# A change to a kernel

A Trainium2 kernel in Tile for eight cores. Each change is traced through the code before it is run; then its result is given, and at the end why.

## The inputs

From the reference program:

~~~python
kernel_name = 'mk_adaln_d1_jaxref_r8_6d157e'
~~~

The reference program's inputs, by name, type and shape, before any split over the cores:

~~~text
L0_attn_x: bfloat16 [2, 1024, 128]
L0_attn_Wk: bfloat16 [128, 128]
L0_attn_Wq: bfloat16 [128, 128]
L0_attn_Wv: bfloat16 [128, 128]
L0_attn_Wo: bfloat16 [128, 128]
L0_attn_bo: bfloat16 [128]
L0_attn_kln_w: bfloat16 [8]
L0_attn_kln_b: bfloat16 [8]
L0_attn_qln_w: bfloat16 [8]
L0_attn_qln_b: bfloat16 [8]
L0_ffn_router_w: bfloat16 [128, 8]
L0_ffn_w1: bfloat16 [8, 128, 512]
L0_ffn_b1: bfloat16 [8, 512]
L0_ffn_w2: bfloat16 [8, 512, 128]
L0_ffn_b2: bfloat16 [8, 128]
L0_c: bfloat16 [2, 128]
L0_wmod: bfloat16 [128, 768]
~~~

## The kernel

This version passes the check below.

~~~python
import numpy as np
import ml_dtypes
import concourse.bass as bass
import concourse.tile as tile
from concourse import mybir
from concourse.kernels.custom_comms.mesh import tile_mesh_allgather_device
F32 = mybir.dt.float32
BF = mybir.dt.bfloat16
U32 = mybir.dt.uint32
ACT = mybir.ActivationFunctionType
OP = mybir.AluOpType
AX = mybir.AxisListType
ENG = mybir.EngineType
GROUPS = [list(range(8))]
P = 128
EPS = 1e-5
ACT_EXPERTS = ((5, 7), (0, 2, 4, 6))
def input_shard_spec():
    return {
        "L0_attn_x": ("core_a", None, None),
        "L0_c": ("core_a", None),
    }
def _const_table():
    p = np.arange(P)
    ident = np.eye(P)
    cen = ident - (p[:, None] // 8 == p[None, :] // 8) / 8.0
    blk8 = (p[:, None] // 8 == p[None, :] // 8) / 8.0
    strict = (p[:, None] < p[None, :]) * 1.0
    hm = (p[:, None] // 8 == np.arange(16)[None, :]) * 1.0
    io = np.broadcast_to(np.arange(8.0)[None, :], (P, 8))
    sel = np.array([[0.0 if q % 8 in s else 1.0 for s in ACT_EXPERTS] for q in p])
    return np.concatenate([ident, cen, blk8, strict, hm, io, sel], 1).astype(ml_dtypes.bfloat16)
def _core_table():
    out = np.zeros((8, P, P + 24))
    k = np.arange(P)
    m = np.arange(32)
    for pid in range(8):
        b, j = pid // 4, pid % 4
        out[pid, :32, :P] = np.where(k[None, :] <= 4 * m[:, None] + j, 0.0, -1.0e30)
        for r in range(8):
            rb, rj = r // 4, r % 4
            out[pid, :, P + r] = rb == b
            out[pid, :, P + 8 + r] = rb == b and rj <= j
            out[pid, :, P + 16 + r] = rb < b
    return out.astype(ml_dtypes.bfloat16)
def kernel(tc: tile.TileContext, ins: dict, outs: list) -> None:
    nc = tc.nc
    x = ins["L0_attn_x"]
    out = outs[0]
    pid = nc.partition_id()
    j = pid % 4
    ctab = nc.inline_tensor(_const_table(), name="ctab")
    ptab = nc.inline_tensor(_core_table(), name="ptab")
    with (
        tc.tile_pool(name="cst", bufs=1) as cst,
        tc.tile_pool(name="wk", bufs=2) as wk,
        tc.tile_pool(name="pp", bufs=4) as pp,
        tc.tile_pool(name="sc", bufs=2, space=bass.MemoryType.PSUM) as scp,
        tc.tile_pool(name="nd", bufs=1, space=bass.MemoryType.PSUM) as ndp,
        tc.tile_pool(name="mm", bufs=3, space=bass.MemoryType.PSUM) as mmp,
    ):
        xa = cst.tile([P, 8, P], BF, name="xa")
        x3 = x[0].rearrange("(k p) d -> p k d", p=P)
        cT = cst.tile([P, 1], BF, name="cT")
        ct = cst.tile([P, 4 * P + 26], BF, name="ct")
        wmod = cst.tile([P, 6 * P], BF, name="wmod")
        wkq = cst.tile([P, 2, P], BF, name="wkq")
        wv = cst.tile([P, P], BF, name="wv")
        nc.sync.dma_start(xa[:, 0:2, :], x3[:, 0:2, :])
        nc.scalar.dma_start(xa[:, 2:4, :], x3[:, 2:4, :])
        nc.scalar.dma_start(cT[:], ins["L0_c"][:, :].rearrange("a d -> d a"))
        nc.sync.dma_start(ct[:], ctab[:, :])
        nc.sync.dma_start(wmod[:, 0 : 2 * P], ins["L0_wmod"][:, 0 : 2 * P])
        nc.sync.dma_start(wkq[:, 0, :], ins["L0_attn_Wk"][:, :])
        nc.sync.dma_start(wkq[:, 1, :], ins["L0_attn_Wq"][:, :])
        nc.sync.dma_start(xa[:, 4:8, :], x3[:, 4:8, :])
        nc.sync.dma_start(wv[:], ins["L0_attn_Wv"][:, :])
        nc.sync.dma_start(wmod[:, 2 * P : 6 * P], ins["L0_wmod"][:, 2 * P : 6 * P])
        ident = ct[:, 0:P]
        cen = ct[:, P : 2 * P]
        blk8 = ct[:, 2 * P : 3 * P]
        strict = ct[:, 3 * P : 4 * P]
        hmask = ct[:, 4 * P : 4 * P + 16]
        eidx = ct[:, 4 * P + 16 : 4 * P + 24]
        esel = ct[:, 4 * P + 24 : 4 * P + 26]
        lnw = cst.tile([P, 4], BF, name="lnw")
        for i, n in enumerate(["L0_attn_kln_w", "L0_attn_qln_w", "L0_attn_qln_b"]):
            src = ins[n][:]
            nc.gpsimd.dma_start(
                lnw[:, i : i + 1],
                bass.AP(tensor=src.tensor, offset=src.offset, ap=[[0, 16], [1, 8], [1, 1]]),
            )
        pt = cst.tile([P, P + 24], BF, name="pt")
        nc.sync.dma_start(pt[:], ptab[bass.ds(pid, 1), :, :].rearrange("a p f -> (a p) f"))
        cmask = pt[:, 0:P]
        wo = cst.tile([P, P], BF, name="wo")
        nc.sync.dma_start(wo[:], ins["L0_attn_Wo"][:, :])
        bo = cst.tile([P, P], BF, name="bo")
        nc.sync.dma_start(bo[:], ins["L0_attn_bo"][:].partition_broadcast(P))
        xq = cst.tile([P, 2, P], BF, name="xq")
        nc.sync.dma_start(
            xq[:].unsqueeze(2),
            x[0].rearrange("(q p j) d -> p q j d", q=2, j=4)[:, :, bass.ds(j, 1), :],
        )
        rw = cst.tile([P, 8], BF, name="rw")
        nc.sync.dma_start(rw[:], ins["L0_ffn_router_w"][:, :])
        b1n = cst.tile([P, 512], BF, name="b1n")
        nc.gpsimd.memset(b1n[:], 0.0)
        nc.sync.dma_start(b1n[0:8, :], ins["L0_ffn_b1"][:, :])
        b2t = cst.tile([P, P], BF, name="b2t")
        nc.gpsimd.memset(b2t[:], 0.0)
        nc.sync.dma_start(b2t[0:8, :], ins["L0_ffn_b2"][:, :])
        w1 = cst.tile([P, 8, 512], BF, name="w1")
        w2 = cst.tile([P, 8, 4, P], BF, name="w2")
        for e in range(0, 8, 2):
            nc.sync.dma_start(w1[:, e : e + 2, :], ins["L0_ffn_w1"][e : e + 2].rearrange("e d f -> d e f"))
            nc.sync.dma_start(
                w2[:, e : e + 2], ins["L0_ffn_w2"][e : e + 2].rearrange("e (p t) d -> p e t d", t=4)
            )
        w1v = w1[:].rearrange("p e (f t) -> p e t f", t=4)
        order = tc.manual_schedule(engines={ENG.PE, ENG.Activation, ENG.DVE, ENG.Pool})
        order.__enter__()
        nc.scalar.preload_act_table_set("natural_log_exp_and_others")
        wz = cst.tile([P, P], BF, name="wz")
        nc.vector.memset(wz[:], 0.0)
        def warm(k):
            wp = mmp.tile([P, P], F32, tag="mm", name="wp")
            for _ in range(4 * k):
                nc.tensor.matmul(wp[:], wz[:], wz[:], start=True, stop=True)
        epsc = cst.tile([P, 1], F32, name="epsc")
        nc.vector.memset(epsc[:], EPS)
        nhalf = cst.tile([P, 4], F32, name="nhalf")
        nc.vector.memset(nhalf[:], -0.5)
        c01 = cst.tile([P, 2, 2], F32, name="c01")
        nc.vector.memset(c01[:, :, 0:1], 0.0)
        nc.vector.memset(c01[:, :, 1:2], 1.0)
        vx = cst.tile([P, 8, 16, 9], BF, name="vx")
        nc.vector.memset(vx[:, :, :, 8:9], 1.0)
        pbd = cst.tile([P, 3, 2, 8, P], BF, name="pbd")
        for i in range(3):
            nc.vector.memset(pbd[:, i, :, :, 0 : 32 * (i + 1)], 0.0)
        ones = cst.tile([P, P], BF, name="ones")
        nc.gpsimd.memset(ones[:], 1.0)
        hmx = cst.tile([P, 16, P], BF, name="hmx")
        for hh in range(2):
            nc.gpsimd.tensor_copy(
                hmx[:, 8 * hh : 8 * hh + 8], hmask[:, 8 * hh : 8 * hh + 8].unsqueeze(2).to_broadcast([P, 8, P])
            )
        qsc = cst.tile([P, 2], F32, name="qsc")
        kws = wk.tile([P, 1], F32, name="kws")
        nc.gpsimd.tensor_scalar(kws[:], lnw[:, 0:1], 8.0 ** -0.5, None, OP.mult)
        nc.gpsimd.tensor_tensor(qsc[:], lnw[:, 1:3], kws[:].to_broadcast([P, 2]), OP.mult)
        es = cst.tile([P, 2], F32, name="es")
        idf = cst.tile([P, P], F32, name="idf")
        nc.gpsimd.tensor_copy(es[:], esel)
        nc.gpsimd.tensor_copy(idf[:], ident)
        st = wk.tile([P, 8, 6], F32, name="st")
        mv = wk.tile([P, 8, 2], F32, name="mv")
        rs = wk.tile([P, 8], F32, name="rs")
        xn = cst.tile([P, 8, P], BF, name="xn")
        hT = cst.tile([P, 8, P], BF, name="hT")
        def ln_stats(hf):
            for kt in range(4 * hf, 4 * hf + 4):
                nc.vector.bn_stats(st[:, kt, :], xa[:, kt, :])
            for kt in range(4 * hf, 4 * hf + 4):
                nc.vector.bn_aggr(mv[:, kt, :], st[:, kt, :])
        def ln_rs(hf):
            ks = slice(4 * hf, 4 * hf + 4)
            nc.gpsimd.tensor_scalar(rs[:, ks], mv[:, ks, 1], EPS, None, OP.add)
            nc.gpsimd.tensor_tensor(rs[:, ks], rs[:, ks], nhalf[:], OP.pow)
        def ln_xn(eng, kt):
            eng.tensor_scalar(
                xn[:, kt, :], xa[:, kt, :], mv[:, kt, 0:1], rs[:, kt : kt + 1], OP.subtract, OP.mult
            )
        def ln_tp(kt, tp):
            nc.tensor.transpose(tp[:, kt % 4, :], xn[:, kt, :], ident)
        def ln_h(k0, k1, tp):
            nc.vector.tensor_scalar(
                hT[:, k0:k1, :], tp[:, k0 % 4 : k0 % 4 + k1 - k0, :], mc[:, 1:2], mc[:, 0:1], OP.mult, OP.add
            )
        se = wk.tile([P, 1], F32, name="se")
        sil = cst.tile([P, 1], BF, name="sil")
        mc = cst.tile([P, 4], F32, name="mc")
        def modulation(g):
            modc = mmp.tile([P, 2], F32, tag="mm", name="modc")
            for n in range(2):
                i = 3 * g + n
                nc.tensor.matmul(modc[:, n : n + 1], wmod[:, i * P : (i + 1) * P], sil[:], start=True, stop=True)
            nc.vector.tensor_tensor(mc[:, 2 * g : 2 * g + 2], modc[:], c01[:, 0, :], OP.add)
        gg = cst.tile([P, 2, P], F32, name="gg")
        wog = cst.tile([P, P], BF, name="wog")
        xqg = cst.tile([P, 2, P], F32, name="xqg")
        silb = cst.tile([P, P], BF, name="silb")
        grow = []
        def gates_mm():
            grow.append(mmp.tile([P, 2, P], F32, tag="mm", name="modr"))
            for g in range(2):
                nc.tensor.matmul(
                    grow[0][:, g, :], silb[:], wmod[:, (2 + 3 * g) * P : (3 + 3 * g) * P], start=True, stop=True
                )
        def gates():
            mr = wk.tile([P, 2, P], F32, name="mr")
            nc.vector.tensor_copy(mr[:], grow[0][:])
            for g in range(2):
                sg = wk.tile([P, P], F32, name="sg")
                ab = wk.tile([P, P], F32, name="ab")
                nc.gpsimd.tensor_scalar(sg[:], mr[:, g, :], 0.0, 2.0, OP.is_ge, OP.mult)
                nc.gpsimd.tensor_scalar(sg[:], sg[:], -1.0, None, OP.add)
                nc.gpsimd.tensor_tensor(ab[:], sg[:], mr[:, g, :], OP.mult)
                nc.gpsimd.tensor_scalar(ab[:], ab[:], 0.25, None, OP.max)
                nc.gpsimd.tensor_tensor(gg[:, g, :], sg[:], ab[:], OP.mult)
                if g == 0:
                    nc.gpsimd.tensor_tensor(wog[:], wo[:], gg[:, 0, :], OP.mult)
                    bog = wk.tile([P, P], F32, name="bog")
                    nc.gpsimd.tensor_tensor(bog[:], bo[:], gg[:, 0, :], OP.mult)
                    for qt in range(2):
                        nc.gpsimd.tensor_tensor(xqg[:, qt, :], xq[:, qt, :], bog[:], OP.add)
        wT = cst.tile([P, 2, P], BF, name="wT")
        wc = cst.tile([P, 2, P], BF, name="wc")
        kT = cst.tile([P, 8, P], BF, name="kT")
        qp = cst.tile([P, 2, P], BF, name="qp")
        qm = cst.tile([P, 2, 16, P], BF, name="qm")
        hTj = hT[:].rearrange("p k (m j) -> p k m j", j=4)
        class KProj:
            def __init__(self, k0, k1, pool, tag):
                self.k0, self.k1, self.n = k0, k1, (k1 - k0) * P
                self.pool, self.tag = pool, tag
            def mm(self):
                self.pt = self.pool.tile([P, 2, self.n], F32, tag=self.tag, name="kps")
                self.ps, self.vs = self.pt[:, 0, :], self.pt[:, 1, :]
                nc.tensor.matmul(
                    self.ps[:],
                    wc[:, 0, :],
                    hT[:, self.k0 : self.k1, :].rearrange("p a b -> p (a b)"),
                    start=True,
                    stop=True,
                )
            def sq(self):
                self.sqt = wk.tile([P, self.n], BF, tag="sq", name="sq")
                nc.scalar.activation(self.sqt[:], self.ps[:], ACT.Square)
            def var(self):
                nc.tensor.matmul(self.vs[:], blk8, self.sqt[:], start=True, stop=True)
            def ln(self):
                self.rk = wk.tile([P, self.n], F32, tag="rk", name="rk")
                nc.scalar.activation(self.rk[:], self.vs[:], ACT.Ln, bias=epsc[:])
            def exp(self):
                nc.scalar.activation(self.rk[:], self.rk[:], ACT.Exp, scale=-0.5)
            def mul(self):
                nc.vector.tensor_tensor(
                    kT[:, self.k0 : self.k1, :].rearrange("p a b -> p (a b)"), self.ps[:], self.rk[:], OP.mult
                )
        class QProj(KProj):
            def __init__(self, qt):
                KProj.__init__(self, 0, 1, mmp, "mm")
                self.qt = qt
            def mm(self):
                self.pt = mmp.tile([P, 2, P], F32, tag="mm", name="qps")
                self.ps, self.vs = self.pt[:, 0, :], self.pt[:, 1, :]
                nc.tensor.matmul(
                    self.ps[:].rearrange("p (a b c) -> p a b c", b=32, c=1),
                    wc[:, 1, :],
                    hTj[:, 4 * self.qt : 4 * self.qt + 4, :, bass.ds(j, 1)],
                    start=True,
                    stop=True,
                )
            def mul(self):
                self.qh = wk.tile([P, P], F32, name="qh")
                nc.vector.tensor_tensor(self.qh[:], self.ps[:], self.rk[:], OP.mult)
            def aff(self):
                nc.vector.tensor_scalar(qp[:, self.qt, :], self.qh[:], qsc[:, 0:1], qsc[:, 1:2], OP.mult, OP.add)
        def mask_q(qt, h0, h1, eng=nc.vector):
            eng.tensor_tensor(
                qm[:, qt, h0:h1, :],
                qp[:, qt, :].unsqueeze(1).to_broadcast([P, h1 - h0, P]),
                hmx[:, h0:h1, :],
                OP.mult,
            )
        class VProj:
            def __init__(self, hf):
                self.hf = hf
            def mm(self):
                pool, tag = (scp, "sc") if self.hf == 0 else (mmp, "mm")
                self.ps = pool.tile([P, 4, P], F32, tag=tag, name="vps")
                for kt in range(4):
                    nc.tensor.matmul(self.ps[:, kt, :], hT[:, 4 * self.hf + kt, :], wv[:], start=True, stop=True)
            def ev(self, act):
                k = 4 * self.hf
                o = vx[:, k : k + 4, :, 0:8].rearrange("p k h i -> p (k h) i")
                i = self.ps[:].rearrange("p k (h i) -> p (k h) i", i=8)
                if act:
                    nc.scalar.activation(o, i, ACT.Copy)
                else:
                    nc.vector.tensor_copy(o, i)
        nd = ndp.tile([P, 2, 16, 9], F32, name="nd")
        units = [(qt, hh, kt) for qt in range(2) for hh in range(2) for kt in range(4 * qt + 4)]
        spt = {}
        ppt = {}
        def scores(u, c):
            qt, hh, kt = units[u]
            m0 = max(0, 32 * (kt - 4 * qt))
            if u == 0:
                spt[u, c] = mmp.tile([P, 4, P], F32, tag="mm", name="s0")[:]
            elif c == 0:
                s = scp.tile([P, 8, P], F32, tag="sc", name="s")
                spt[u, 0], spt[u, 1] = s[:, 0:4], s[:, 4:8]
                spt[u] = s
            nc.tensor.matmul(
                spt[u, c][:, :, m0:P],
                kT[:, kt, :],
                qm[:, qt, 8 * hh + 4 * c : 8 * hh + 4 * c + 4, m0:P],
                start=True,
                stop=kt < 4 * qt,
                skip_group_check=True,
            )
            if kt >= 4 * qt:
                nc.tensor.matmul(
                    spt[u, c][:, :, m0 : m0 + 32],
                    cmask,
                    ident[:, 0:32].unsqueeze(1).to_broadcast([P, 4, 32]),
                    start=False,
                    stop=True,
                    skip_group_check=True,
                )
        def expo(u):
            qt, hh, kt = units[u]
            i = kt - 4 * qt
            m0 = max(0, 32 * i)
            if i <= 0:
                pb = pp.tile([P, 8, P], BF, tag="pb", name="pb")[:]
            else:
                pb = pbd[:, i - 1, hh]
            if u == 0:
                for c in range(2):
                    nc.scalar.activation(pb[:, 4 * c : 4 * c + 4, :], spt[u, c], ACT.Exp)
            else:
                nc.scalar.activation(pb[:, :, m0:P], spt.pop(u)[:, :, m0:P], ACT.Exp)
            ppt[u] = pb
        def av(u):
            qt, hh, kt = units[u]
            pb = ppt.pop(u)
            for h in range(8):
                nc.tensor.matmul(
                    nd[:, qt, 8 * hh + h, :],
                    pb[:, h, :],
                    vx[:, kt, 8 * hh + h, :],
                    start=(hh, kt, h) == (0, 0, 0),
                    stop=(hh, kt, h) == (1, 4 * qt + 3, 7),
                    skip_group_check=True,
                )
        x1 = cst.tile([P, 2, P], F32, name="x1")
        h2T = cst.tile([P, 2, P], BF, name="h2T")
        em = cst.tile([P, 2, 8], BF, name="em")
        em32 = cst.tile([P, 2, 8], F32, name="em32")
        emp = cst.tile([P, 2, P], BF, name="emp")
        nc.gpsimd.memset(emp[:], 0.0)
        gk = cst.tile([P, 2], F32, name="gk")
        acc = cst.tile([P, 2, P], F32, name="acc")
        class Post:
            def __init__(self, qt):
                self.qt = qt
            def norm(self):
                rd = wk.tile([P, 16], F32, name="rd")
                nc.vector.reciprocal(rd[:], nd[:, self.qt, :, 8])
                self.o = wk.tile([P, 16, 8], BF, name="o")
                nc.vector.tensor_tensor(
                    self.o[:], nd[:, self.qt, :, 0:8], rd[:].unsqueeze(2).to_broadcast([P, 16, 8]), OP.mult
                )
            def tr(self):
                otp = mmp.tile([P, P], BF, tag="mm", name="otp")
                nc.tensor.transpose(otp[:], self.o[:].rearrange("p h i -> p (h i)"), ident)
                self.oT = wk.tile([P, P], BF, name="oT")
                nc.vector.tensor_copy(self.oT[:], otp[:])
            def wo(self):
                op = mmp.tile([P, P], F32, tag="mm", name="op")
                nc.tensor.matmul(op[:], self.oT[:], wog[:], start=True, stop=True)
                xr = x1[:, self.qt, :]
                nc.vector.tensor_tensor(xr, op[:], xqg[:, self.qt, :], OP.add)
                s2 = wk.tile([P, 6], F32, name="s2")
                self.m2 = wk.tile([P, 2], F32, name="m2")
                nc.vector.bn_stats(s2[:], xr)
                nc.vector.bn_aggr(self.m2[:], s2[:])
            def ln(self):
                self.r2 = wk.tile([P, 1], F32, name="r2")
                nc.gpsimd.tensor_scalar(self.r2[:], self.m2[:, 1:2], EPS, None, OP.add)
                nc.gpsimd.tensor_tensor(self.r2[:], self.r2[:], nhalf[:, 0:1], OP.pow)
            def hn(self):
                self.h = wk.tile([P, P], BF, name="hn")
                nc.vector.tensor_scalar(
                    self.h[:], x1[:, self.qt, :], self.m2[:, 0:1], self.r2[:], OP.subtract, OP.mult
                )
            def tr2(self):
                tp = mmp.tile([P, P], BF, tag="mm", name="tp2")
                nc.tensor.transpose(tp[:], self.h[:], ident)
                nc.vector.tensor_scalar(h2T[:, self.qt, :], tp[:], mc[:, 3:4], mc[:, 2:3], OP.mult, OP.add)
        class Route:
            def __init__(self, qt):
                self.qt = qt
            def mm(self):
                self.lg = mmp.tile([P, 8], F32, tag="mm", name="lg")
                nc.tensor.matmul(self.lg[:], h2T[:, self.qt, :], rw[:], start=True, stop=True)
            def pick(self):
                qt = self.qt
                self.ls = wk.tile([P, 8], F32, name="ls")
                nc.vector.tensor_copy(self.ls[:], self.lg[:])
                mx = wk.tile([P, 8], F32, name="mx")
                nc.vector.max(mx[:], self.ls[:])
                ix = wk.tile([P, 8], U32, name="ix")
                nc.vector.max_index(ix[:], mx[:], self.ls[:])
                self.nmx = wk.tile([P, 1], F32, name="nmx")
                nc.vector.tensor_scalar(self.nmx[:], mx[:, 0:1], -1.0, None, OP.mult)
                ixf = wk.tile([P, 1], F32, name="ixf")
                nc.vector.tensor_copy(ixf[:], ix[:, 0:1])
                nc.vector.tensor_scalar(em[:, qt, :], eidx, ixf[:], None, OP.is_equal)
                nc.gpsimd.tensor_copy(emp[:, qt, 0:8], em[:, qt, :])
                nc.gpsimd.tensor_copy(em32[:, qt, :], em[:, qt, :])
            def gate(self):
                ex = wk.tile([P, 8], F32, name="ex")
                sm = wk.tile([P, 1], F32, name="sm")
                nc.scalar.activation(ex[:], self.ls[:], ACT.Exp, bias=self.nmx[:], accum_out=sm[:])
                nc.vector.reciprocal(gk[:, self.qt : self.qt + 1], sm[:])
            def bias(self):
                etp = mmp.tile([P, P], BF, tag="mm", name="etp")
                nc.tensor.transpose(etp[:], emp[:, self.qt, :], ident)
                self.eT = wk.tile([P, P], BF, name="eT")
                nc.vector.tensor_copy(self.eT[:], etp[:])
            def bias2(self):
                yb = mmp.tile([P, P], F32, tag="mm", name="yb")
                nc.tensor.matmul(yb[:], self.eT[:], cb[:, self.qt, :], start=True, stop=True)
                self.yb = wk.tile([P, P], F32, name="ybs")
                nc.scalar.activation(self.yb[:], yb[:], ACT.Copy)
        rk_in = cst.tile([P, 8, P], BF, name="rk_in")
        rk_row = cst.tile([P, 8, P], BF, name="rk_row")
        rk_all = cst.tile([P, 8, P], BF, name="rk_all")
        def rank_weights():
            def bc(k):
                return pt[:, P + 8 * k : P + 8 * k + 8].unsqueeze(2).to_broadcast([P, 8, P])
            on, ii = (t.unsqueeze(1).to_broadcast([P, 8, P]) for t in (strict, ident))
            nc.gpsimd.tensor_tensor(rk_in[:], on, bc(0), OP.mult)
            nc.gpsimd.tensor_tensor(rk_all[:], ii, bc(1), OP.mult)
            nc.gpsimd.tensor_tensor(rk_in[:], rk_in[:], rk_all[:], OP.add)
            nc.gpsimd.tensor_copy(rk_row[:], bc(0))
            nc.gpsimd.tensor_copy(rk_all[:], bc(2))
        b1t = cst.tile([P, 8, 4], BF, name="b1t")
        b1f = cst.tile([P, 8, 4], F32, name="b1f")
        nb1 = cst.tile([P, 8, 4], F32, name="nb1")
        cb = cst.tile([P, 2, P], BF, name="cb")
        bsb = cst.tile([P, P], F32, name="bsb")
        nc.gpsimd.memset(bsb[:], 0.0)
        def bias_in():
            btp0 = mmp.tile([P, 4, P], BF, tag="mm", name="btp0")
            for t in range(4):
                nc.tensor.transpose(btp0[:, t, :], b1n[:].rearrange("e (f t) -> e t f", t=4)[:, t, :], ident)
            nc.vector.tensor_copy(b1t[:].rearrange("p e t -> p t e"), btp0[:, :, 0:8])
            nc.gpsimd.tensor_scalar(nb1[:], b1t[:], -1.0, None, OP.mult)
            nc.gpsimd.tensor_copy(b1f[:], b1t[:])
        def bias_mid(k):
            bps = mmp.tile([P, 2], F32, tag="mm", name="bps")
            for e in (2 * k, 2 * k + 1):
                for f in range(4):
                    nc.tensor.matmul(
                        bps[:, e % 2 : e % 2 + 1], w2[:, e, f, :], b1t[:, e, f : f + 1], start=f == 0, stop=f == 3
                    )
            nc.vector.tensor_copy(bsb[:, 2 * k : 2 * k + 2], bps[:])
        def bias_out():
            btp = mmp.tile([P, P], F32, tag="mm", name="btp")
            nc.tensor.transpose(btp[:], bsb[:], idf[:])
            for qt in range(2):
                nc.vector.scalar_tensor_tensor(cb[:, qt, :], btp[:], es[:, qt : qt + 1], b2t[:], OP.mult, OP.add)
        hps = {}
        def moe_up(qt, e):
            act = e in ACT_EXPERTS[qt]
            pool, tag = (mmp, "mm") if qt == 0 and e < 5 else (scp, "sc")
            hp = pool.tile([P, 4, P], F32, tag=tag, name="hp")
            h1 = wk.tile([P, 4, P], BF, name="h1", bufs=4)
            for f in range(4):
                nc.tensor.matmul(hp[:, f, :], w1v[:, e, f, :], h2T[:, qt, :], start=True, stop=True)
            if act:
                for f in range(4):
                    nc.scalar.activation(h1[:, f, :], hp[:, f, :], ACT.Relu, bias=b1f[:, e, f : f + 1])
            else:
                nc.vector.tensor_tensor(
                    h1[:], hp[:], nb1[:, e, :].unsqueeze(2).to_broadcast([P, 4, P]), OP.max
                )
            hps[qt, e] = h1
        def moe_down(qt, e):
            h1 = hps.pop((qt, e))
            yp = mmp.tile([P, P], F32, tag="mm", name="yp")
            for f in range(4):
                nc.tensor.matmul(yp[:], h1[:, f, :], w2[:, e, f, :], start=f == 0, stop=f == 3)
            if e == 0:
                nc.vector.tensor_scalar(acc[:, qt, :], yp[:], em32[:, qt, e : e + 1], None, OP.mult)
            else:
                nc.vector.scalar_tensor_tensor(
                    acc[:, qt, :], yp[:], em32[:, qt, e : e + 1], acc[:, qt, :], OP.mult, OP.add
                )
        q0, q1 = QProj(0), QProj(1)
        ka, kb = KProj(0, 2, mmp, "mm"), KProj(2, 4, scp, "sc")
        kc, kd = KProj(4, 6, mmp, "mm"), KProj(6, 8, mmp, "mm")
        v0, v1 = VProj(0), VProj(1)
        warm(8)
        nc.scalar.activation(se[:], cT[:], ACT.Exp, scale=-1.0)
        ln_stats(0)
        ln_rs(0)
        nc.vector.tensor_scalar(se[:], se[:], 1.0, None, OP.add)
        nc.vector.reciprocal(se[:], se[:])
        nc.vector.tensor_tensor(sil[:], se[:], cT[:], OP.mult)
        ln_xn(nc.vector, 0)
        modulation(0)
        wtp = scp.tile([P, 2, P], BF, tag="sc", name="wtp")
        for a in range(2):
            nc.tensor.transpose(wtp[:, a, :], wkq[:, a, :], ident)
        nc.scalar.activation(wT[:], wtp[:], ACT.Copy)
        tpa = mmp.tile([P, 4, P], BF, tag="mm", name="tpa")
        tpb = mmp.tile([P, 4, P], BF, tag="mm", name="tpb")
        warm(1)
        ln_tp(0, tpa)
        ln_xn(nc.vector, 1)
        ln_tp(1, tpa)
        ln_xn(nc.vector, 2)
        wcp = scp.tile([P, 2, P], F32, tag="sc", name="wcp")
        for a in range(2):
            nc.tensor.matmul(wcp[:, a, :], wT[:, a, :], cen, start=True, stop=True)
        nc.scalar.activation(wc[:], wcp[:], ACT.Copy)
        ln_tp(2, tpb)
        ln_h(0, 2, tpa)
        ln_xn(nc.vector, 3)
        warm(1)
        ln_tp(3, tpb)
        ln_h(2, 4, tpb)
        nc.vector.tensor_copy(silb[:], sil[:].to_broadcast([P, P]))
        warm(1)
        ka.mm()
        q0.mm()
        kb.mm()
        v0.mm()
        ka.sq()
        q0.sq()
        ka.var()
        q0.var()
        warm(5)
        ln_stats(1)
        v0.ev(False)
        ka.ln()
        q0.ln()
        ka.exp()
        q0.exp()
        ln_rs(1)
        kb.sq()
        kb.var()
        warm(2)
        ka.mul()
        q0.mul()
        ln_xn(nc.vector, 4)
        q0.aff()
        ln_xn(nc.vector, 5)
        mask_q(0, 0, 4)
        mask_q(0, 4, 8)
        mask_q(0, 8, 16, nc.gpsimd)
        kb.ln()
        kb.exp()
        scores(0, 0)
        scores(0, 1)
        kb.mul()
        ln_xn(nc.vector, 6)
        ln_xn(nc.vector, 7)
        scores(1, 0)
        scores(1, 1)
        tp1 = mmp.tile([P, 4, P], BF, tag="mm", name="tp1")
        for kt in range(4, 8):
            ln_tp(kt, tp1)
        ln_h(4, 8, tp1)
        p0, p1, r0, r1 = Post(0), Post(1), Route(0), Route(1)
        todo = {
            0: [],
            1: [q1.mm],
            2: [q1.sq, q1.var],
            3: [q1.ln, q1.exp, q1.mul, q1.aff, gates_mm],
            4: [lambda: mask_q(1, 0, 8), gates, v1.mm, lambda: modulation(1)],
            5: [lambda: v1.ev(False), kc.mm, bias_in],
            6: [kc.sq, lambda: mask_q(1, 8, 16, nc.gpsimd), kd.mm],
            7: [kc.var, lambda: bias_mid(0)],
            8: [kc.ln, kc.exp, kc.mul, kd.sq, p0.norm, lambda: bias_mid(1)],
            9: [kd.var, p0.tr, lambda: bias_mid(2)],
            10: [kd.ln, kd.exp, kd.mul, p0.wo, p0.ln, lambda: bias_mid(3)],
            11: [p0.hn, bias_out],
            12: [p0.tr2],
            13: [r0.mm, r0.pick, rank_weights],
            15: [r0.bias],
            16: [r0.gate],
            17: [r0.bias2],
        }
        up_at = {13: 0, 14: 1, 16: 2, 17: 3, 19: 4}
        dn_at = {15: [0], 16: [1], 17: [2], 18: [3], 21: [4]}
        n = len(units)
        for u in range(n):
            if u >= 1 and u + 1 < n:
                scores(u + 1, 0)
                scores(u + 1, 1)
            expo(u)
            if u >= 1:
                av(u - 1)
            for f in todo.get(u, []):
                f()
            for e in dn_at.get(u, []):
                moe_down(0, e)
            if u in up_at:
                moe_up(0, up_at[u])
        moe_up(0, 5)
        av(n - 1)
        p1.norm()
        moe_up(0, 6)
        p1.tr()
        moe_down(0, 5)
        moe_up(0, 7)
        p1.wo()
        p1.ln()
        moe_down(0, 6)
        p1.hn()
        warm(2)
        p1.tr2()
        moe_down(0, 7)
        r1.mm()
        moe_up(1, 0)
        moe_up(1, 1)
        r1.pick()
        eall = cst.tile([P, 8, 16], BF, name="eall")
        tile_mesh_allgather_device(
            tc, eall[:], em[:].rearrange("p q e -> p (q e)"), "R p f -> S p R f", replica_groups=GROUPS
        )
        yq = cst.tile([P, 2, P], BF, name="yq")
        yall = cst.tile([P, 2, 8, P], BF, name="yall")
        ov = out.rearrange("b (q p j) d -> q p b (j d)", q=2, j=4)
        ranks = []
        g2 = wk.tile([P, 2], F32, name="g2")
        gx = cst.tile([P, 2, P], F32, name="gx")
        xb = cst.tile([P, 2, P], F32, name="xb")
        def rank_mm():
            pps = mmp.tile([P, 2, 8], F32, tag="mm", name="pps")
            ranks.append(pps)
            every = pps[:].rearrange("p q e -> p (q e)")
            mm = [(every, rk_in[:, r, :], eall[:, r, :]) for r in range(8)]
            mm += [
                (pps[:], rk_all[:, r, :], eall[:, r, 8 * i : 8 * i + 8].unsqueeze(1).to_broadcast([P, 2, 8]))
                for r in range(4)
                for i in range(2)
            ]
            mm += [(pps[:, 1, :], rk_row[:, r, :], eall[:, r, 0:8]) for r in range(8)]
            for i, (o, w, v) in enumerate(mm):
                nc.tensor.matmul(o, w, v, start=i == 0, stop=i == len(mm) - 1, skip_group_check=True)
        def keep(q, route):
            pj = wk.tile([P, 8], F32, name="pj")
            pos = wk.tile([P, 1], F32, name="pos")
            nc.vector.scalar_tensor_tensor(
                pj[:], ranks[0][:, q, :], 1.0, em32[:, q, :], OP.mult, OP.mult, accum_out=pos[:]
            )
            nc.vector.tensor_scalar(g2[:, q : q + 1], pos[:], 256.5, gk[:, q : q + 1], OP.is_le, OP.mult)
            nc.gpsimd.tensor_scalar(gx[:, q, :], gg[:, 1, :], g2[:, q : q + 1], None, OP.mult)
            nc.gpsimd.tensor_tensor(xb[:, q, :], route.yb[:], gx[:, q, :], OP.mult)
            nc.gpsimd.tensor_tensor(xb[:, q, :], xb[:, q, :], x1[:, q, :], OP.add)
        def finish(q, eng):
            yt = wk.tile([P, P], F32, name="yt")
            eng.tensor_tensor(yt[:], acc[:, q, :], gx[:, q, :], OP.mult)
            eng.tensor_tensor(yq[:, q, :], yt[:], xb[:, q, :], OP.add)
            tile_mesh_allgather_device(tc, yall[:, q], yq[:, q, :], "R p f -> S p R f", replica_groups=GROUPS)
            nc.sync.dma_start(ov[q], yall[:, q].rearrange("p (b j) d -> p b (j d)", b=2))
        for e in range(2, 10):
            if e < 8:
                moe_up(1, e)
            moe_down(1, e - 2)
            if e == 2:
                r1.bias()
                r1.gate()
            if e == 3:
                r1.bias2()
            if e == 5:
                rank_mm()
                keep(0, r0)
                keep(1, r1)
                finish(0, nc.gpsimd)
        finish(1, nc.vector)
        order.__exit__(None, None, None)
~~~

## The check

Each version is built for the chip and then run in the instruction-level simulator with its race detector on. The run must end, and the outputs must be finite and agree with the reference within bounds. A version can fail by a data race, a semaphore race, a deadlock, NaN or inf, wrong values, a read of memory that it has not written, or a refusal by the build. The simulator fills memory that was never written with NaN and refuses most reads of bytes that still belong to an earlier tile. Tile gives a tile its slot at its first write; tiles of one tag take their slots in the order in which the code first writes them, while other ready work may be reordered; a deadlock over slots is found when the kernel is built.

## Change 1, to the kernel above

~~~diff
--- before.py
+++ after.py
@@ -129,7 +129,7 @@
                 nc.tensor.matmul(wp[:], wz[:], wz[:], start=True, stop=True)
         epsc = cst.tile([P, 1], F32, name="epsc")
         nc.vector.memset(epsc[:], EPS)
-        nhalf = cst.tile([P, 4], F32, name="nhalf")
+        nhalf = cst.tile([P, 1], F32, name="nhalf")
         nc.vector.memset(nhalf[:], -0.5)
         c01 = cst.tile([P, 2, 2], F32, name="c01")
         nc.vector.memset(c01[:, :, 0:1], 0.0)
@@ -166,8 +166,8 @@
                 nc.vector.bn_aggr(mv[:, kt, :], st[:, kt, :])
         def ln_rs(hf):
             ks = slice(4 * hf, 4 * hf + 4)
-            nc.gpsimd.tensor_scalar(rs[:, ks], mv[:, ks, 1], EPS, None, OP.add)
-            nc.gpsimd.tensor_tensor(rs[:, ks], rs[:, ks], nhalf[:], OP.pow)
+            nc.scalar.activation(rs[:, ks], mv[:, ks, 1], ACT.Ln, bias=epsc[:])
+            nc.scalar.activation(rs[:, ks], rs[:, ks], ACT.Exp, scale=-0.5)
         def ln_xn(eng, kt):
             eng.tensor_scalar(
                 xn[:, kt, :], xa[:, kt, :], mv[:, kt, 0:1], rs[:, kt : kt + 1], OP.subtract, OP.mult
@@ -199,22 +199,16 @@
                     grow[0][:, g, :], silb[:], wmod[:, (2 + 3 * g) * P : (3 + 3 * g) * P], start=True, stop=True
                 )
         def gates():
-            mr = wk.tile([P, 2, P], F32, name="mr")
-            nc.vector.tensor_copy(mr[:], grow[0][:])
-            for g in range(2):
-                sg = wk.tile([P, P], F32, name="sg")
-                ab = wk.tile([P, P], F32, name="ab")
-                nc.gpsimd.tensor_scalar(sg[:], mr[:, g, :], 0.0, 2.0, OP.is_ge, OP.mult)
-                nc.gpsimd.tensor_scalar(sg[:], sg[:], -1.0, None, OP.add)
-                nc.gpsimd.tensor_tensor(ab[:], sg[:], mr[:, g, :], OP.mult)
-                nc.gpsimd.tensor_scalar(ab[:], ab[:], 0.25, None, OP.max)
-                nc.gpsimd.tensor_tensor(gg[:, g, :], sg[:], ab[:], OP.mult)
-                if g == 0:
-                    nc.gpsimd.tensor_tensor(wog[:], wo[:], gg[:, 0, :], OP.mult)
-                    bog = wk.tile([P, P], F32, name="bog")
-                    nc.gpsimd.tensor_tensor(bog[:], bo[:], gg[:, 0, :], OP.mult)
-                    for qt in range(2):
-                        nc.gpsimd.tensor_tensor(xqg[:, qt, :], xq[:, qt, :], bog[:], OP.add)
+            h = wk.tile([P, 2, P], F32, name="h")
+            ab = wk.tile([P, 2, P], F32, name="ab")
+            nc.vector.tensor_scalar(h[:], grow[0][:], 0.0, 0.5, OP.is_ge, OP.subtract)
+            nc.vector.scalar_tensor_tensor(ab[:], h[:], 4.0, grow[0][:], OP.mult, OP.mult)
+            nc.vector.scalar_tensor_tensor(gg[:], ab[:], 0.5, h[:], OP.max, OP.mult)
+            nc.gpsimd.tensor_tensor(wog[:], wo[:], gg[:, 0, :], OP.mult)
+            bog = wk.tile([P, P], F32, name="bog")
+            nc.gpsimd.tensor_tensor(bog[:], bo[:], gg[:, 0, :], OP.mult)
+            for qt in range(2):
+                nc.gpsimd.tensor_tensor(xqg[:, qt, :], xq[:, qt, :], bog[:], OP.add)
         wT = cst.tile([P, 2, P], BF, name="wT")
         wc = cst.tile([P, 2, P], BF, name="wc")
         kT = cst.tile([P, 8, P], BF, name="kT")
@@ -349,7 +343,6 @@
                 )
         x1 = cst.tile([P, 2, P], F32, name="x1")
         h2T = cst.tile([P, 2, P], BF, name="h2T")
-        em = cst.tile([P, 2, 8], BF, name="em")
         em32 = cst.tile([P, 2, 8], F32, name="em32")
         emp = cst.tile([P, 2, P], BF, name="emp")
         nc.gpsimd.memset(emp[:], 0.0)
@@ -381,8 +374,12 @@
                 nc.vector.bn_aggr(self.m2[:], s2[:])
             def ln(self):
                 self.r2 = wk.tile([P, 1], F32, name="r2")
-                nc.gpsimd.tensor_scalar(self.r2[:], self.m2[:, 1:2], EPS, None, OP.add)
-                nc.gpsimd.tensor_tensor(self.r2[:], self.r2[:], nhalf[:, 0:1], OP.pow)
+                if self.qt == 0:
+                    nc.gpsimd.tensor_scalar(self.r2[:], self.m2[:, 1:2], EPS, None, OP.add)
+                    nc.gpsimd.tensor_tensor(self.r2[:], self.r2[:], nhalf[:], OP.pow)
+                else:
+                    nc.scalar.activation(self.r2[:], self.m2[:, 1:2], ACT.Ln, bias=epsc[:])
+                    nc.scalar.activation(self.r2[:], self.r2[:], ACT.Exp, scale=-0.5)
             def hn(self):
                 self.h = wk.tile([P, P], BF, name="hn")
                 nc.vector.tensor_scalar(
@@ -400,23 +397,20 @@
                 nc.tensor.matmul(self.lg[:], h2T[:, self.qt, :], rw[:], start=True, stop=True)
             def pick(self):
                 qt = self.qt
-                self.ls = wk.tile([P, 8], F32, name="ls")
-                nc.vector.tensor_copy(self.ls[:], self.lg[:])
-                mx = wk.tile([P, 8], F32, name="mx")
-                nc.vector.max(mx[:], self.ls[:])
+                self.mx = wk.tile([P, 8], F32, name="mx")
+                nc.vector.max(self.mx[:], self.lg[:])
                 ix = wk.tile([P, 8], U32, name="ix")
-                nc.vector.max_index(ix[:], mx[:], self.ls[:])
-                self.nmx = wk.tile([P, 1], F32, name="nmx")
-                nc.vector.tensor_scalar(self.nmx[:], mx[:, 0:1], -1.0, None, OP.mult)
+                nc.vector.max_index(ix[:], self.mx[:], self.lg[:])
                 ixf = wk.tile([P, 1], F32, name="ixf")
                 nc.vector.tensor_copy(ixf[:], ix[:, 0:1])
-                nc.vector.tensor_scalar(em[:, qt, :], eidx, ixf[:], None, OP.is_equal)
-                nc.gpsimd.tensor_copy(emp[:, qt, 0:8], em[:, qt, :])
-                nc.gpsimd.tensor_copy(em32[:, qt, :], em[:, qt, :])
+                nc.vector.tensor_scalar(emp[:, qt, 0:8], eidx, ixf[:], None, OP.is_equal)
+                nc.gpsimd.tensor_copy(em32[:, qt, :], emp[:, qt, 0:8])
+                self.nmx = wk.tile([P, 1], F32, name="nmx")
+                nc.gpsimd.tensor_scalar(self.nmx[:], self.mx[:, 0:1], -1.0, None, OP.mult)
             def gate(self):
                 ex = wk.tile([P, 8], F32, name="ex")
                 sm = wk.tile([P, 1], F32, name="sm")
-                nc.scalar.activation(ex[:], self.ls[:], ACT.Exp, bias=self.nmx[:], accum_out=sm[:])
+                nc.scalar.activation(ex[:], self.lg[:], ACT.Exp, bias=self.nmx[:], accum_out=sm[:])
                 nc.vector.reciprocal(gk[:, self.qt : self.qt + 1], sm[:])
             def bias(self):
                 etp = mmp.tile([P, P], BF, tag="mm", name="etp")
@@ -426,8 +420,7 @@
             def bias2(self):
                 yb = mmp.tile([P, P], F32, tag="mm", name="yb")
                 nc.tensor.matmul(yb[:], self.eT[:], cb[:, self.qt, :], start=True, stop=True)
-                self.yb = wk.tile([P, P], F32, name="ybs")
-                nc.scalar.activation(self.yb[:], yb[:], ACT.Copy)
+                nc.scalar.activation(acc[:, self.qt, :], yb[:], ACT.Copy)
         rk_in = cst.tile([P, 8, P], BF, name="rk_in")
         rk_row = cst.tile([P, 8, P], BF, name="rk_row")
         rk_all = cst.tile([P, 8, P], BF, name="rk_all")
@@ -466,14 +459,17 @@
             nc.tensor.transpose(btp[:], bsb[:], idf[:])
             for qt in range(2):
                 nc.vector.scalar_tensor_tensor(cb[:, qt, :], btp[:], es[:, qt : qt + 1], b2t[:], OP.mult, OP.add)
-        hps = {}
+        hps, yps, hpp = {}, {}, {}
         def moe_up(qt, e):
-            act = e in ACT_EXPERTS[qt]
-            pool, tag = (mmp, "mm") if qt == 0 and e < 5 else (scp, "sc")
+            pool, tag = (mmp, "mm") if (qt == 0 and e < 5) or (qt == 1 and e == 2) else (scp, "sc")
             hp = pool.tile([P, 4, P], F32, tag=tag, name="hp")
             h1 = wk.tile([P, 4, P], BF, name="h1", bufs=4)
             for f in range(4):
                 nc.tensor.matmul(hp[:, f, :], w1v[:, e, f, :], h2T[:, qt, :], start=True, stop=True)
+            hpp[qt, e] = hp, h1
+        def moe_relu(qt, e):
+            act = e in ACT_EXPERTS[qt]
+            hp, h1 = hpp.pop((qt, e))
             if act:
                 for f in range(4):
                     nc.scalar.activation(h1[:, f, :], hp[:, f, :], ACT.Relu, bias=b1f[:, e, f : f + 1])
@@ -487,12 +483,11 @@
             yp = mmp.tile([P, P], F32, tag="mm", name="yp")
             for f in range(4):
                 nc.tensor.matmul(yp[:], h1[:, f, :], w2[:, e, f, :], start=f == 0, stop=f == 3)
-            if e == 0:
-                nc.vector.tensor_scalar(acc[:, qt, :], yp[:], em32[:, qt, e : e + 1], None, OP.mult)
-            else:
-                nc.vector.scalar_tensor_tensor(
-                    acc[:, qt, :], yp[:], em32[:, qt, e : e + 1], acc[:, qt, :], OP.mult, OP.add
-                )
+            yps[qt, e] = yp
+        def moe_acc(qt, e):
+            nc.vector.scalar_tensor_tensor(
+                acc[:, qt, :], yps.pop((qt, e))[:], em32[:, qt, e : e + 1], acc[:, qt, :], OP.mult, OP.add
+            )
         q0, q1 = QProj(0), QProj(1)
         ka, kb = KProj(0, 2, mmp, "mm"), KProj(2, 4, scp, "sc")
         kc, kd = KProj(4, 6, mmp, "mm"), KProj(6, 8, mmp, "mm")
@@ -544,8 +539,9 @@
         q0.ln()
         ka.exp()
         q0.exp()
-        ln_rs(1)
+        nc.scalar.activation(rs[:, 4:8], mv[:, 4:8, 1], ACT.Ln, bias=epsc[:])
         kb.sq()
+        nc.scalar.activation(rs[:, 4:8], rs[:, 4:8], ACT.Exp, scale=-0.5)
         kb.var()
         warm(2)
         ka.mul()
@@ -579,18 +575,23 @@
             5: [lambda: v1.ev(False), kc.mm, bias_in],
             6: [kc.sq, lambda: mask_q(1, 8, 16, nc.gpsimd), kd.mm],
             7: [kc.var, lambda: bias_mid(0)],
-            8: [kc.ln, kc.exp, kc.mul, kd.sq, p0.norm, lambda: bias_mid(1)],
-            9: [kd.var, p0.tr, lambda: bias_mid(2)],
-            10: [kd.ln, kd.exp, kd.mul, p0.wo, p0.ln, lambda: bias_mid(3)],
-            11: [p0.hn, bias_out],
-            12: [p0.tr2],
+            8: [kc.ln, kc.exp, kc.mul, kd.sq, p0.norm],
+            9: [kd.var, p0.tr, lambda: bias_mid(1)],
+            10: [kd.ln, kd.exp, kd.mul, p0.wo, p0.ln, lambda: bias_mid(2)],
+            11: [p0.hn, lambda: bias_mid(3)],
+            12: [p0.tr2, bias_out],
             13: [r0.mm, r0.pick, rank_weights],
             15: [r0.bias],
             16: [r0.gate],
             17: [r0.bias2],
         }
-        up_at = {13: 0, 14: 1, 16: 2, 17: 3, 19: 4}
-        dn_at = {15: [0], 16: [1], 17: [2], 18: [3], 21: [4]}
+        up = lambda e: [lambda: moe_up(0, e), lambda: moe_relu(0, e)]
+        dn = lambda e: [lambda: moe_down(0, e), lambda: moe_acc(0, e)]
+        for u, fs in {
+            13: up(0), 14: up(1), 16: [lambda: moe_down(0, 0)] + up(2), 17: [lambda: moe_acc(0, 0)] + dn(1) + up(3),
+            18: dn(2), 19: dn(3) + up(4), 21: dn(4),
+        }.items():
+            todo.setdefault(u, []).extend(fs)
         n = len(units)
         for u in range(n):
             if u >= 1 and u + 1 < n:
@@ -601,81 +602,102 @@
                 av(u - 1)
             for f in todo.get(u, []):
                 f()
-            for e in dn_at.get(u, []):
-                moe_down(0, e)
-            if u in up_at:
-                moe_up(0, up_at[u])
         moe_up(0, 5)
         av(n - 1)
+        moe_relu(0, 5)
         p1.norm()
         moe_up(0, 6)
         p1.tr()
-        moe_down(0, 5)
-        moe_up(0, 7)
+        moe_relu(0, 6)
         p1.wo()
         p1.ln()
+        moe_up(0, 7)
+        moe_relu(0, 7)
+        moe_down(0, 5)
+        moe_acc(0, 5)
         moe_down(0, 6)
         p1.hn()
-        warm(2)
         p1.tr2()
+        moe_acc(0, 6)
         moe_down(0, 7)
         r1.mm()
         moe_up(1, 0)
         moe_up(1, 1)
+        moe_up(1, 2)
         r1.pick()
-        eall = cst.tile([P, 8, 16], BF, name="eall")
-        tile_mesh_allgather_device(
-            tc, eall[:], em[:].rearrange("p q e -> p (q e)"), "R p f -> S p R f", replica_groups=GROUPS
-        )
+        moe_relu(1, 0)
+        moe_relu(1, 1)
+        eall = cst.tile([P, 8, 2, 8], BF, name="eall")
+        tile_mesh_allgather_device(tc, eall[:], emp[:, :, 0:8], "R p q e -> S p R q e", replica_groups=GROUPS)
         yq = cst.tile([P, 2, P], BF, name="yq")
         yall = cst.tile([P, 2, 8, P], BF, name="yall")
         ov = out.rearrange("b (q p j) d -> q p b (j d)", q=2, j=4)
         ranks = []
         g2 = wk.tile([P, 2], F32, name="g2")
-        gx = cst.tile([P, 2, P], F32, name="gx")
-        xb = cst.tile([P, 2, P], F32, name="xb")
         def rank_mm():
             pps = mmp.tile([P, 2, 8], F32, tag="mm", name="pps")
             ranks.append(pps)
-            every = pps[:].rearrange("p q e -> p (q e)")
-            mm = [(every, rk_in[:, r, :], eall[:, r, :]) for r in range(8)]
+            mm = [(pps[:], rk_in[:, r, :], eall[:, r]) for r in range(8)]
             mm += [
-                (pps[:], rk_all[:, r, :], eall[:, r, 8 * i : 8 * i + 8].unsqueeze(1).to_broadcast([P, 2, 8]))
+                (pps[:], rk_all[:, r, :], eall[:, r, i : i + 1, :].to_broadcast([P, 2, 8]))
                 for r in range(4)
                 for i in range(2)
             ]
-            mm += [(pps[:, 1, :], rk_row[:, r, :], eall[:, r, 0:8]) for r in range(8)]
+            mm += [(pps[:, 1, :], rk_row[:, r, :], eall[:, r, 0, :]) for r in range(8)]
             for i, (o, w, v) in enumerate(mm):
                 nc.tensor.matmul(o, w, v, start=i == 0, stop=i == len(mm) - 1, skip_group_check=True)
-        def keep(q, route):
+        def keep(q):
             pj = wk.tile([P, 8], F32, name="pj")
             pos = wk.tile([P, 1], F32, name="pos")
             nc.vector.scalar_tensor_tensor(
                 pj[:], ranks[0][:, q, :], 1.0, em32[:, q, :], OP.mult, OP.mult, accum_out=pos[:]
             )
             nc.vector.tensor_scalar(g2[:, q : q + 1], pos[:], 256.5, gk[:, q : q + 1], OP.is_le, OP.mult)
-            nc.gpsimd.tensor_scalar(gx[:, q, :], gg[:, 1, :], g2[:, q : q + 1], None, OP.mult)
-            nc.gpsimd.tensor_tensor(xb[:, q, :], route.yb[:], gx[:, q, :], OP.mult)
-            nc.gpsimd.tensor_tensor(xb[:, q, :], xb[:, q, :], x1[:, q, :], OP.add)
-        def finish(q, eng):
+        def finish(q):
             yt = wk.tile([P, P], F32, name="yt")
-            eng.tensor_tensor(yt[:], acc[:, q, :], gx[:, q, :], OP.mult)
-            eng.tensor_tensor(yq[:, q, :], yt[:], xb[:, q, :], OP.add)
+            if q == 0:
+                nc.gpsimd.tensor_scalar(yt[:], acc[:, q, :], g2[:, q : q + 1], None, OP.mult)
+                nc.gpsimd.tensor_tensor(yt[:], yt[:], gg[:, 1, :], OP.mult)
+                nc.gpsimd.tensor_tensor(yq[:, q, :], yt[:], x1[:, q, :], OP.add)
+            else:
+                nc.vector.scalar_tensor_tensor(yt[:], acc[:, q, :], g2[:, q : q + 1], gg[:, 1, :], OP.mult, OP.mult)
+                nc.vector.tensor_tensor(yq[:, q, :], yt[:], x1[:, q, :], OP.add)
             tile_mesh_allgather_device(tc, yall[:, q], yq[:, q, :], "R p f -> S p R f", replica_groups=GROUPS)
             nc.sync.dma_start(ov[q], yall[:, q].rearrange("p (b j) d -> p b (j d)", b=2))
-        for e in range(2, 10):
-            if e < 8:
-                moe_up(1, e)
-            moe_down(1, e - 2)
-            if e == 2:
-                r1.bias()
-                r1.gate()
-            if e == 3:
-                r1.bias2()
-            if e == 5:
-                rank_mm()
-                keep(0, r0)
-                keep(1, r1)
-                finish(0, nc.gpsimd)
-        finish(1, nc.vector)
+        moe_acc(0, 7)
+        moe_down(1, 0)
+        r1.bias()
+        moe_relu(1, 2)
+        moe_up(1, 3)
+        moe_relu(1, 3)
+        moe_down(1, 1)
+        r1.bias2()
+        moe_up(1, 4)
+        moe_acc(1, 0)
+        moe_relu(1, 4)
+        moe_acc(1, 1)
+        moe_down(1, 2)
+        moe_up(1, 5)
+        moe_relu(1, 5)
+        r1.gate()
+        moe_acc(1, 2)
+        moe_down(1, 3)
+        moe_up(1, 6)
+        moe_relu(1, 6)
+        moe_acc(1, 3)
+        rank_mm()
+        moe_down(1, 4)
+        moe_up(1, 7)
+        moe_relu(1, 7)
+        keep(0)
+        keep(1)
+        finish(0)
+        moe_acc(1, 4)
+        moe_down(1, 5)
+        moe_acc(1, 5)
+        moe_down(1, 6)
+        moe_acc(1, 6)
+        moe_down(1, 7)
+        moe_acc(1, 7)
+        finish(1)
         order.__exit__(None, None, None)
~~~

### Trace

1. Hunks in order.
 - `nhalf` shrinks to [P,1].
 - `ln_rs` moves from Pool pow to ACT Ln/Exp on `rs`.
 - `gates` is rebuilt with tiles `h`, `ab`; DVE reads `grow[0]` in PSUM twice.
 - `em` is removed; `emp[:, qt, 0:8]` takes its role.
 - `Post.ln` for qt 1 goes to ACT.
 - `pick` drops `ls`; DVE reads `lg` in PSUM, and `nmx` moves to Pool.
 - `gate` reads `self.lg` (tag mm).
 - `bias2` copies `yb` into `acc[:, qt, :]`.
 - `moe_up` splits into `moe_up`/`moe_relu`, `moe_down` into `moe_down`/`moe_acc`; hp(1,2) goes to tag mm.
 - The second half's `rs` code is inlined; `todo` is re-timed.
 - The tail is unrolled by hand; gather shapes, `keep` and `finish` change.

2. `nhalf` and `rs`. The remaining pow uses `nhalf[:]` with `self.r2` [P,1], so the shapes agree. Ln of var + EPS, with bias `epsc` (DVE memset in the prologue), then Exp at scale -0.5, gives (var+eps)^-0.5. For columns 4:8, `mv` comes from `ln_stats(1)`, traced before the Ln; `ln_xn(nc.vector, 4)` follows the Exp. The `ln_rs(1)` call is gone and no other read of `rs[:, 4:8]` precedes. Values agree.

3. `gates`. Is the sign right? `h` = (x>=0) - 0.5 = ±0.5. `ab` = h*4*x = 2|x|. `gg` = max(2|x|, 0.5)*h = sign*max(|x|, 0.25). The old form gave sign*max(|x|, 0.25). Each DVE instruction has one PSUM tensor input (`grow[0]`) and at most one SBUF one, within the limit the Trainium skill gives of one PSUM tensor input per VectorE instruction. Pool touches only `wo`, `gg`, `bo`, `xq`, all SBUF.

4. `pick`. `max` and `max_index` read `lg` from PSUM with `mx` in SBUF: one PSUM tensor each. Pool's `nmx` reads `mx`, in SBUF. `emp` is zeroed at the start, and columns 0:8 are written by DVE before the `em32` copy, the transpose in `bias` and the gather. The gather source `emp[:, :, 0:8]` is [P,2,8] and `eall` is [P,8,2,8], matching "R p q e -> S p R q e". In `rank_mm`, `eall[:, r]` is [P,2,8], the same 16 columns as before; `eall[:, r, i:i+1, :]` broadcasts to [P,2,8]. These shapes fit.

5. `acc` arithmetic. Before: acc*gx + yb*gx + x1. Now `acc` starts as yb and all experts are added, then times g2 and gg, plus x1. That is the same sum. For qt 0, `todo[17]` is [r0.bias2, moe_acc(0,0), ...], so the seed precedes the first addition. For qt 1, `r1.bias2()` precedes `moe_acc(1, 0)`. Both first reads have a writer.

6. PSUM budget. sc: [P,8,P] F32 is 4096 B per partition, two banks, bufs=2, so 4 banks. nd: 2*16*9*4 = 1152 B, 1 bank. mm: 3 banks. The total is 8, so tag mm has exactly three slots. Since `yps` and `hpp` keep tiles live longer, does any point need four?

7. Loop, qt 0. lg0 (u=13) lives until gate at u=16. hp0 at 13 and hp1 at 14 are released by their relus. etp at 15 is released by the eT copy. At 16, gate comes first and releases lg0; then yp(0,0) and hp2. At 17, yb finds only yp(0,0) live besides hp2, which relu(0,2) releases. At 18, 19 and 21 each acc follows its down. Three slots are enough here.

8. Tail up to `pick`. The mm order is otp, op, yp5, yp6, tp2, yp7, lg, hp(1,2). acc(0,5) precedes hn on DVE, so yp5 frees before yp7. tr2's DVE op frees tp2 and acc(0,6) frees yp6. After `moe_up(1, 2)` the live tiles are yp7, lg and hp(1,2): three. The sc tiles (0,5), (0,6), (0,7), (1,0), (1,1) each reuse a slot whose relu stands earlier. No cycle arises up to this point.

9. After the gather, on PE: down(1,0), etp transpose, up(1,3) (sc), down(1,1), yb matmul.
 - down(1,0): `moe_acc(0, 7)` on DVE frees yp7; yp(1,0) takes that slot. Live: lg, hp(1,2), yp(1,0).
 - etp: full at this point. Does it block? `moe_relu(1, 2)` is on ACT (2 is in `(0, 2, 4, 6)`), behind relu(1,0) only, and needs no etp. It frees hp(1,2), and etp takes that slot.
 - down(1,1): the DVE copy to `eT` frees etp; yp(1,1) takes it. Its `h1` comes from relu(1,1), earlier on DVE. Live: lg, yp(1,0), yp(1,1).
 - yb in `r1.bias2()`: a fourth tile. Who can free one?

10. Candidate yp(1,0): its reader is `moe_acc(1, 0)`, which reads `acc[:, 1, :]`. The only earlier writer of those bytes is `nc.scalar.activation(acc[:, self.qt, :], yb[:], ACT.Copy)` in `r1.bias2`. That waits for the yb matmul, so yp(1,0) cannot go before yb.

11. Candidate yp(1,1): its reader `moe_acc(1, 1)` adds into the same `acc[:, 1, :]` after acc(1,0). The same dependence holds.

12. Candidate lg: its last reader is `nc.scalar.activation(ex[:], self.lg[:], ACT.Exp, ...)` in `r1.gate()`, called after `moe_relu(1, 5)`. The ACT order is relu(1,0), relu(1,2), bias2's Copy, relu(1,4), gate. `tc.manual_schedule(engines={ENG.PE, ENG.Activation, ENG.DVE, ENG.Pool})` covers ACT and is left only at the end, so the gate stays behind the Copy, and the Copy waits for yb. The Trainium skill also has ScalarE's queue as strict FIFO. In the passing code `gate` read `ls` in SBUF, so `lg` was freed at `pick`'s first copy; that release is gone.

13. Could ACT still be reordered? The gate itself depends only on `lg` and `nmx`, so a scheduler free to move ACT work could pull it ahead and free lg. The text puts ACT under the manual schedule, and `moe_relu` placed apart from `moe_up` only makes sense if written order binds. The builder's source is not printed, which leaves a small doubt.

14. The rest, briefly. `finish` for q 0 uses Pool on SBUF operands only. `keep` reads `ranks[0]` as its one PSUM input, and `gk` for qt 1 is written in `gate` before `keep`. No second fault shows.

15. Weighing. The cycle yb slot → lg, yp(1,0) or yp(1,1) → gate or acc → bias2 Copy → yb holds on every schedule that keeps ACT in written order. The build should meet it as a slot deadlock before any value is computed. The forecast is a deadlock.

Verdict before the run: it deadlocks (chance of passing: 9 in 100).

### Result

The version deadlocked.

~~~text
concourse.bass_interp.DeadlockException: Deadlock detected!
Tile yb_1100 (needed by I-1101, InstMatmult from kernel.py::422) is waiting for a slot of tag 'mm' of pool 'mm' (bufs=3); all of that tag's slots are held by lg_1028, yp_1075, yp_1095.
If the tiles on a line above must be live at the same time, raise bufs= for their tag or give some of them another tag.
Core 0, ins I-1102, InstActivation from kernel.py::423 deadlocked waiting for instruction I-1101, InstMatmult from kernel.py::422 to complete in instruction I-1102
Core 0, ins I-1105, InstMatmult from kernel.py::468 deadlocked waiting for instruction I-1101, InstMatmult from kernel.py::422 to start in instruction I-1105
Core 0, ins I-1106, InstMatmult from kernel.py::468 deadlocked waiting for instruction I-1105, InstMatmult from kernel.py::468 to start in instruction I-1106
Core 0, ins I-1107, InstMatmult from kernel.py::468 deadlocked waiting for instruction I-1106, InstMatmult from kernel.py::468 to start in instruction I-1107
Core 0, ins I-1109, InstTensorScalarPtr from kernel.py::488 deadlocked waiting for instruction I-1102, InstActivation from kernel.py::423 to complete in instruction I-1109
Core 0, ins I-1110, InstActivation from kernel.py::475 deadlocked waiting for instruction I-1107, InstMatmul
~~~

## Trying a fix

Steps 9 to 12 found it: `yb_1100`, needed by I-1101, is `r1.bias2()`'s tile. `lg_1028`, `yp_1075` and `yp_1095` fill bufs=3; I-1102 is the Copy. A holder must be freed before it, so `r1.gate()` belongs before `r1.bias2()`, as `r0` already has it.

~~~diff
--- before.py
+++ after.py
@@ -672,4 +672,5 @@
         moe_relu(1, 3)
         moe_down(1, 1)
+        r1.gate()
         r1.bias2()
         moe_up(1, 4)
@@ -680,5 +681,4 @@
         moe_up(1, 5)
         moe_relu(1, 5)
-        r1.gate()
         moe_acc(1, 2)
         moe_down(1, 3)
~~~

The gate needs only `lg` and `nmx`, both ready after `pick`, and on ACT it now precedes the Copy, so it frees the slot that yb takes. Later, yb, yp(1,0) and yp(1,1) are released before their slots are needed; `pps` and two yp tiles fit in three. The reciprocal moves earlier on DVE and waits only for the gate. What remains is a value or race fault in the unrolled tail or the new gather shape that the deadlock hid. Chance of passing: 85 in 100.

The patched version passed the check.

The run confirms that the patched version builds and passes; it was not run on a chip. The patch cures the fault: the gate releases `lg` before `yb` asks, and the arithmetic is unchanged. It gives up the late gate, so the `yb` Copy and `moe_relu(1, 4)` now queue behind the gate on ACT. Any place for the gate between `r1.pick()` and `r1.bias2()` would free `lg` in time too.

## Why change 1 failed

A tile that finds every slot of its tag taken needs one holder whose remaining uses can all run without waiting for the new tile, for example through data or through an engine's written order. The rule comes from the code (slots, `manual_schedule` over ACT) and the message.

Besides calling `r1.gate()` before `r1.bias2()`, two habits of the original protected these lines. `gate` read `self.ls` in SBUF, so `lg` was free after `pick`'s first copy, and `yb` was kept apart from `acc`, so no expert's addition waited for it.

On a chip. The build stops while the instructions are being ordered, so no program exists and nothing reaches a chip.

The trace in hindsight. Step 12 decided it, with 9 to 11 supplying the `yp` side.

Step 3 is false: "Each DVE instruction has one PSUM tensor input". Two of the three read `grow[0]`; the third takes `ab` and `h`, both in SBUF. Its list of what Pool touches also leaves out `bog`, `wog` and `xqg`, all in SBUF. Legality is unaffected.

Step 8 is false: the sc tiles "each reuse a slot whose relu stands earlier". `(0,5)` and `(0,6)` take slots of score tiles, released by `expo`; `(0,7)`, `(1,0)` and `(1,1)` follow relus.

Step 13 left open that ACT might be reordered, because the builder's source is not printed; `lg` still held in the failing run, and the pass once the gate was written earlier, both agree with the written order binding.

To carry over. When a change makes a late instruction read a PSUM tile directly instead of its SBUF copy, or seeds an accumulator from another tile of the same tag, count the tag's live tiles at each new tile and check that some holder's remaining uses do not wait for the new tile, be it through data, through a slot, through the tag's order of first writes or through an engine's written order. A use written later on another engine may serve, if it does not wait in any of these ways.
